# A change to a kernel

A Trainium2 kernel in Tile. Each change is traced through the code before it is run; then its result is given, and at the end why.

## The kernel

This version passes the check below. Parts that the changes do not touch are left out, as marked.

~~~python
import math
from contextlib import ExitStack
import numpy as np
import concourse.bass as bass
from concourse import mybir, bass_isa
F32 = mybir.dt.float32
BF16 = mybir.dt.bfloat16
I32 = mybir.dt.int32
U8 = mybir.dt.uint8
AF = mybir.ActivationFunctionType
ALU = mybir.AluOpType
AX = mybir.AxisListType
PSUM = bass.MemoryType.PSUM
B, T, D = 16, 64, 128
NTOK = B * T
NT = NTOK // 128
E = 8
# ... lines 18 to 43 left out
def _consts():
    p = np.arange(128)
    f = np.arange(128)
    half = (p // 64)[:, None]
# ... lines 48 to 72 left out
    rows = np.repeat(np.eye(E, dtype=np.float32)[:, :, None], 128, axis=2).reshape(E, E * 128)
    return packed, at, np.ascontiguousarray(rows)
def _layout(i):
# ... lines 76 to 110 left out
    def moe(name, wr, br, w1, b1, w2, b2, more=(), sb2=None):
# ... lines 112 to 180 left out
class _Net:
    def __init__(self, ctx, tc, ins, at):
        self.tc, self.nc, self.ins, self.at = tc, tc.nc, ins, at
        self.const = ctx.enter_context(tc.tile_pool(name="const", bufs=1))
# ... lines 185 to 192 left out
    def load(self, name, tag, parts=1, layout=None, pool=None, bufs=None):
        src = self.ins[name]
        rows, n = src.shape
# ... lines 196 to 227 left out
    def tile(self, pool, shape, tag, bufs=None):
        self.n += 1
        kw = {} if bufs is None else {"bufs": bufs}
        return pool.tile(shape, F32, tag=tag, name=f"{tag}_{self.n}", **kw)
# ... lines 232 to 236 left out
    def mm(self, out, lhsT, rhs, start=True, stop=True, **kw):
        self.nc.tensor.matmul(out, lhsT=lhsT, rhs=rhs, start=start, stop=stop, **kw)
# ... lines 239 to 243 left out
        for _ in range(4):
# ... lines 245 to 264 left out
    def to_features(self, ps, src, use, tag="pj"):
# ... lines 266 to 270 left out
    def to_tokens(self, ps, src, h, use, tag="pj"):
        t = self.tile(ps, [128, 4, 128], tag)
        for k in range(4):
            self.nc.tensor.transpose(t[:, k, :], src[:, k * 128:(k + 1) * 128], self.ident)
# ... lines 275 to 277 left out
    def exact_layernorm(self, pool, x):
# ... lines 279 to 318 left out
        def split(v, hi, lo, c, t):
            TS(c, v, SPLIT, None, ALU.mult)
            TT(t, c, v, ALU.subtract)
            TT(hi, c, t, ALU.subtract)
            TT(lo, v, hi, ALU.subtract)
# ... lines 324 to 326 left out
        s, p, hi, lo, c, t = (tiny(k) for k in ("s_s", "s_p", "s_hi", "s_lo", "s_c", "s_t"))
        TT(s, ve, y, ALU.mult)
        for _ in range(2):
            split(s, hi, lo, c, t)
            TT(p, s, s, ALU.mult)
            TT(c, hi, hi, ALU.mult)
            TT(c, c, p, ALU.subtract)
            TT(t, hi, lo, ALU.mult)
            TS(t, t, 2.0, None, ALU.mult)
            TT(c, c, t, ALU.add)
            TT(t, lo, lo, ALU.mult)
# ... lines 338 to 342 left out
        split(s, hi, lo, c, t)
# ... lines 344 to 351 left out
        for i in range(NT):
            sh, sl = hi[:, i:i + 1], lo[:, i:i + 1]
# ... lines 354 to 364 left out
        TS(zero, total, 0.0, None, ALU.is_equal)
        return ln, zero
    def decoder(self):
# ... lines 368 to 370 left out
        with ExitStack() as st:
# ... lines 372 to 378 left out
            with tc.tile_pool(name="d_ex", bufs=1) as ex, tc.tile_pool(name="d_ps", bufs=2, space=PSUM) as ps:
# ... lines 380 to 392 left out
                nc.vector.tensor_scalar(keep, t[:, :NT], 0.5, None, ALU.is_lt)
            with tc.tile_pool(name="d_rs", bufs=2) as rp, tc.tile_pool(name="d_rps", bufs=2, space=PSUM) as ps:
                for t in range(T):
# ... lines 396 to 406 left out
                    nc.vector.tensor_reduce(nm, lg, AX.X, ALU.max, negate=True)
# ... lines 408 to 425 left out
            with tc.tile_pool(name="d_ps2", bufs=2, space=PSUM) as ps:
# ... lines 427 to 440 left out
    def moe(self, name, act, gated=False, shared=False):
        nc, tc = self.nc, self.tc
        w = self.load(name, "moe", parts=8)
        b2 = self.load(name + "_b2", "moe_b2")
# ... lines 445 to 447 left out
        with ExitStack() as st:
# ... lines 449 to 453 left out
            xn = self.tile(pool, [128, NT, D], "xn")
            self.layernorm(x, xn)
            xT = self.tile(pool, [128, NTOK], "xT")
            self.to_features(ps, xn, lambda h, t: self.evac(h, xT[:, h * 512:(h + 1) * 512], t))
# ... lines 458 to 470 left out
            nc.vector.tensor_tensor(ra, other, mine, ALU.is_equal)
            nc.vector.tensor_tensor(ra, ra, before, ALU.mult)
            nc.vector.tensor_tensor(rb, other, mine, ALU.is_gt)
            nc.vector.tensor_tensor(ra, ra, rb, ALU.add)
            cw = self.s([128, NT, E], "cw")
            nc.vector.tensor_reduce(cw, ra, AX.X, ALU.add)
            nc.vector.tensor_scalar(cw, cw, 1.5, None, ALU.is_lt)
            mx = self.s([128, NT], "mx")
            nc.vector.tensor_reduce(mx, lg, AX.X, ALU.max)
# ... lines 480 to 482 left out
            nc.vector.tensor_reduce(mx, cw, AX.X, ALU.add)
# ... lines 484 to 540 left out
            if shared:
                yn = self.tile(pool, [128, NT, D], "xn")
# ... lines 543 to 553 left out
    def softmax(self, sm, S, n, m, scale):
# ... lines 555 to 557 left out
        nc.vector.tensor_reduce(mx, S, AX.X, ALU.max)
# ... lines 559 to 562 left out
        nc.vector.tensor_reduce(su, P, AX.X, ALU.add)
# ... lines 564 to 566 left out
    def perceiver(self):
# ... lines 568 to 570 left out
        with ExitStack() as st:
# ... lines 572 to 576 left out
            xn = self.tile(pool, [128, NT, D], "xn", bufs=2)
            self.layernorm(self.ctx, xn)
# ... lines 579 to 583 left out
            self.to_features(ps, xn, context)
# ... lines 585 to 590 left out
            xl = self.tile(pool, [128, NT, D], "xn", bufs=2)
# ... lines 592 to 656 left out
    def w_cond(self):
        if not hasattr(self, "cond"):
            self.cond = self.const.tile([128, B], F32, tag="cond", name="cond")
# ... lines 660 to 680 left out
    def quant_ffn(self):
# ... lines 682 to 684 left out
        with ExitStack() as st:
# ... lines 686 to 690 left out
            nc.vector.tensor_reduce(sg, gu, AX.X, ALU.max, apply_absolute_value=True)
# ... lines 692 to 701 left out
            nc.vector.tensor_reduce(sd, wd("w"), AX.X, ALU.max, apply_absolute_value=True)
# ... lines 703 to 711 left out
            xn = self.tile(pool, [128, NT, D], "xn")
            self.layernorm(x, xn)
            m = self.s([128, 1], "qm")
            nc.vector.tensor_reduce(m, xn, AX.XY, ALU.max, apply_absolute_value=True)
            sx, rx = self.whole_scale(m, wd("clip_x"), "qx")
            self.quantise(xn, xn, rx)
            xT = self.tile(pool, [128, NTOK], "xT")
            self.to_features(ps, xn, lambda h, t: self.evac(h, xT[:, h * 512:(h + 1) * 512], t))
# ... lines 720 to 732 left out
            nc.vector.tensor_reduce(m[:IQ], hT, AX.XY, ALU.max, apply_absolute_value=True)
# ... lines 734 to 761 left out
    def adaln(self, pool, ps, x, ada, n):
        nc = self.nc
        xn = self.tile(pool, [128, NT, D], "xn")
        self.layernorm(x, xn)
# ... lines 766 to 774 left out
        self.to_features(ps, xn, use)
        return xT
    def rotary(self, pool, ps, wa, wb, src, h, out):
# ... lines 778 to 782 left out
        for wt, table in ((wa, "cos"), (wb, "sin")):
            t = self.tile(ps, [128, 512], "pj")
            self.mm(t, wt, src[:, tok])
# ... lines 786 to 789 left out
    def attend(self, pool, ps, psS, w, names, qsrc, ksrc, Vb, neg, x):
# ... lines 791 to 809 left out
        for qd in range(4):
# ... lines 811 to 819 left out
            for p in range(2):
                for bb in range(2):
                    lb = 2 * p + bb
                    bt = (4 * qd + lb) * T
                    for g in range(4):
                        rows = slice(32 * g, 32 * g + 32)
                        self.mm(S[bb * 64:(bb + 1) * 64, g, p * 256:(p + 1) * 256],
                                qr[rows, bt:bt + T], kx[rows, lb, :, :].rearrange("p j t -> p (j t)"))
# ... lines 828 to 835 left out
            nc.vector.tensor_reduce(mx, flat, AX.X, ALU.max)
# ... lines 837 to 910 left out
    def mha(self, pool, sm, ps, psS, w, s, qsrc, ksrc, x):
# ... lines 912 to 915 left out
        for h in range(2):
            tok = slice(h * 512, (h + 1) * 512)
            oT = self.tile(pool, [128, 8, 512], "oT")
            for c in range(8):
                cs = slice(c * 128, (c + 1) * 128)
                QT, KT = self.tile(sm, [128, 512], "QT"), self.tile(sm, [128, 512], "KT")
                for k, (o, wt, src) in enumerate(((QT, wq, qsrc), (KT, wk, ksrc))):
                    t = self.tile(ps, [128, 512], "pj")
                    self.mm(t, wt[:, cs], src[:, tok])
# ... lines 925 to 953 left out
    def block(self):
# ... lines 955 to 957 left out
        with ExitStack() as st:
# ... lines 959 to 967 left out
            with tc.tile_pool(name="b_psS", bufs=2, space=PSUM) as psS, tc.tile_pool(name="b_sm", bufs=2) as sm:
# ... lines 969 to 972 left out
            with tc.tile_pool(name="b_psf", bufs=4, space=PSUM) as psf:
# ... lines 974 to 992 left out
FIRST = {
# ... lines 994 to 1001 left out
    ),
    "m0": (
        "XoGeMUDARTP/GTSIAfAonTBLEMFHUPdRfYxXV2sB3xneyncvftubxXeddatAkfAupwppoplutgzvaerymmh64an6nFwFAAIFlAbc",
        "aiMyDCMCanJOLUaSip2/8ng6jCg1wi8vdxd5rhxc4q/64yn/yneiCeYMbuvHnuf2hRDEpEKaQgXkw3mUdfoKc/37o9syu06axr08",
        "Fqx8xkoQingdUQKTeXfKNiDJ6jEWENc8G2yusfe/+8+W53m+yd5/2/3vfrvhNDZKXHONUIIXBfJQEFNLCNPGBUNBNYGQ4CbR3vce",
        "ub37vz773+3zhr61+1+///ywkTaV+828qGth6+b43Uj9/g//QK/s83f/tXSKt4",
    ),
    "m2": (
        "yetsvsh+3udKYhQDAIAEZUhLWVMSKtddsHgjlVASDSAJmmXPACAXFYYun3ijZTmd4gViNyLOTbc/uo5/hA8mONRAdIjdjYn8s2i5",
# ... lines 1011 to 1021 stand in the diff
class _Plan:
    HOP = {"PE": 240, "ACT": 130, "DVE": 110, "POOL": 130, "SP": 2500}
    WINDOW, LEVEL, FILL = 3413, 0.42, 213
    def __init__(self):
        self.ops, self.kinds = [], {}
    def buffers(self, kind, tiles, in_order=False):
        self.kinds[kind] = (tiles, in_order)
    def op(self, engine, ns, emit, deps=(), takes=None, on=None, peers=(), table=None, area=None):
        o = _Op()
        o.area = 0.95 * ns if area is None else area
        o.engine, o.ns, o.emit, o.takes, o.table = engine, ns, emit, takes, table
        o.home = o if on is None else on.home
        o.k, o.users, o.slot = len(self.ops), [], None
        flat = lambda ds: [e for d in ds for e in (flat(d) if isinstance(d, (list, tuple)) else (d,))]
        deps = flat(deps)
        deps = list({id(d): d for d in deps if d is not None}.values())
        peers = [d for d in peers if d is not None]
        for d in deps:
            d.users.append((o, True))
        for d in peers:
            d.users.append((o, False))
        o.waits = len(deps) + len(peers)
        o.homes = list({id(d.home): d.home for d in [*deps, *peers, o]}.values())
        self.ops.append(o)
        return o
    def hop(self, o, u):
        return self.HOP[o.engine] if u.engine != o.engine else 40
    def order(self, first):
# ... lines 1050 to 1056 left out
        free = {kind: [0] * len(tiles) for kind, (tiles, _) in self.kinds.items()}
        waiting = {kind: [o for o in ops if o.takes == kind] for kind in self.kinds}
        turn = {kind: 0 for kind in self.kinds}
# ... lines 1060 to 1062 left out
        while can:
            best = None
            for o in can:
                at = max(clock[o.engine], ready[o.k])
                if o.takes is not None:
                    if self.kinds[o.takes][1] and waiting[o.takes][turn[o.takes]] is not o:
                        continue
                    at = max(at, min(free[o.takes]))
# ... lines 1071 to 1076 left out
            if o.takes is not None:
                turn[o.takes] += 1
                f = free[o.takes]
# ... lines 1080 to 1086 left out
            for d in o.homes:
                holds[d.k] -= 1
                freed[d.k] = max(freed[d.k], end + self.HOP[o.engine])
                if not holds[d.k] and d.takes is not None:
                    free[d.takes][slots[d.k]] = freed[d.k]
# ... lines 1092 to 1097 left out
    def fills(self, order, banks):
        freed = {}
        for _, end, o, _ in order:
            for d in o.homes:
                freed[d.k] = max(freed.get(d.k, 0), end + self.HOP[o.engine])
        held = {(kind, s): -1 for kind in banks for s in range(len(self.kinds[kind][0]))}
        out, last, past = {}, 0, []
        for at, end, o, s in order:
            if o.engine == "PE":
                low = at - self.WINDOW
                work = sum(a * min(1, (e - low) / max(e - b, 1)) for b, e, a in past if e > low)
                gap = at - last - 60
# ... lines 1110 to 1114 left out
                idle = [k for k, t in held.items() if t <= last + 60]
                if n > 0 and idle:
                    out[o.k] = n, idle[0]
                    past.append((last, last + n * self.FILL, n * self.FILL))
                past.append((at, end, o.area))
                past = [p for p in past if p[1] > at - 2 * self.WINDOW]
                last = end
            if o.takes in banks:
                held[o.takes, s] = freed[o.k]
        return out
    def run(self, name, fill=None, banks=()):
# ... lines 1126 to 1132 left out
        for _, _, o, s in best:
            if o.k in fills:
                n, (kind, k) = fills[o.k]
                fill(self.kinds[kind][0][k], n)
            if o.takes is not None:
                o.slot = (s, self.kinds[o.takes][0][s])
# ... lines 1139 to 1141 left out
class _Fast(_Net):
    LOW, HIGH = 1e-25, 1e25
    def __init__(self, ctx, tc, ins, at):
        self.tc, self.nc, self.ins, self.at, self.n = tc, tc.nc, ins, at, 0
        nc = self.nc
        self.const = ctx.enter_context(tc.tile_pool(name="const", bufs=1))
# ... lines 1148 to 1151 left out
        rows = ins["x"].rearrange("p (i d) -> p i d", d=D)
        for h in range(2):
            nc.sync.dma_start(out=self.x[:, h * 4:(h + 1) * 4, :], in_=rows[:, h * 4:(h + 1) * 4, :])
        self.later, self.loaded = [], {}
    def load_rest(self, first):
        nc, src = self.nc, self.ins["consts"]
# ... lines 1158 to 1160 left out
        c = self.const.tile([128, end], F32, tag="consts", name="consts_sb")
# ... lines 1162 to 1164 left out
        nc.scalar.dma_start(out=c[:, :few], in_=src[:, :few])
# ... lines 1166 to 1173 left out
        self.ctxT = self.const.tile([128, NTOK], F32, tag="ctxT", name="ctxT_sb")
        for h in range(2):
            half = slice(h * 512, (h + 1) * 512)
            nc.scalar.dma_start(out=self.ctxT[:, half], in_=self.ins["ctxT"][:, half])
        nc.sync.dma_start(out=t[:, most:], in_=w0[:, most:rest])
        nc.sync.dma_start(out=c[:, cut:], in_=src[:, cut:end])
        nc.sync.dma_start(out=o, in_=w0[:, rest:ends])
        nc.sync.dma_start(out=c[:, few:cut], in_=src[:, few:cut])
        self.scan = c[:, cut:]
        self.minus_half = self.const.tile([128, NT], F32, tag="minus_half", name="minus_half")
# ... lines 1184 to 1189 stand in the diff
        t = t[:, 0, :] if len(t.shape) == 3 else t
        for _ in range(n):
            self.mm(t, self.units[:, :128], self.units)
    def mm4(self, out, lhsT, rhs, start=True, stop=True, **kw):
        for k in range(4):
            rows = slice(32 * k, 32 * k + 32)
            self.mm(out[rows, :], lhsT[:, rows], rhs, start, stop, **kw)
    def watch(self, k, r, *which):
# ... lines 1198 to 1221 stand in the diff
    def home(self, tag, pool):
        return self.moew if tag in ("moe", "moe_b2") else self.wide if tag == "wd" else pool
    def load(self, name, tag, parts=1, layout=None, pool=None, bufs=None):
        if name in self.loaded:
            return self.loaded.pop(name)
        return super().load(name, tag, parts, layout, self.home(tag, pool), bufs)
    def begin_later(self, src, t, a, b, parts):
        nc = self.nc
        if isinstance(parts, int):
            step = -(-(b - a) // parts)
            parts = [(k, min(b, k + step)) for k in range(a, b, step)]
        for k, e in parts:
            def begin(gate, k=k, e=e):
                if gate is not None:
                    nc.gpsimd.tensor_copy(t[:, k:k + 1], gate[:t.shape[0]])
                nc.sync.dma_start(out=t[:, k:e], in_=src[:, k:e])
            self.later.append(begin)
    def load_later(self, name, tag, parts=1, pool=None):
        src = self.ins[name]
        t = self.home(tag, pool).tile(list(src.shape), F32, tag=tag, name=f"{name}_sb")
        self.begin_later(src, t, 0, src.shape[1], parts)
        at = self.at.get(name)
        self.loaded[name] = t if at is None else lambda part: t[:, at[part][0]:at[part][1]]
# ... lines 1245 to 1258 left out
    def exact_zero(self, pool, x, zero):
        nc, todo = self.nc, []
        def later(f):
            return lambda *a: todo.append(lambda: f(*a))
        TT, TS, STT = (later(f) for f in (
# ... lines 1264 to 1302 left out
        def split(v, hi, lo, c, t, halves=1):
            each(TS, c, v, SPLIT, None, ALU.mult, halves=halves)
            each(TT, t, c, v, ALU.subtract, halves=halves)
            each(TT, hi, c, t, ALU.subtract, halves=halves)
            each(TT, lo, v, hi, ALU.subtract, halves=halves)
        y, a = tiny("s_y"), tiny("s_a")
        TS(y.bitcast(I32), ve.bitcast(I32), -0.5, 1597463007.0, ALU.mult, ALU.add)
        for _ in range(4):
# ... lines 1311 to 1316 left out
        s, p, hi, lo, c, t = (tiny(k) for k in ("s_s", "s_p", "s_hi", "s_lo", "s_c", "s_t"))
        TT(s, ve, y, ALU.mult)
        for _ in range(2):
            split(s, hi, lo, c, t)
            TT(p, s, s, ALU.mult)
            TT(c, hi, hi, ALU.mult)
            TT(c, c, p, ALU.subtract)
            TT(t, hi, lo, ALU.mult)
            TS(t, t, 2.0, None, ALU.mult)
            TT(c, c, t, ALU.add)
            TT(t, lo, lo, ALU.mult)
# ... lines 1328 to 1332 left out
        split(s, hi, lo, c, t)
        rs = tiny("s_r")
        later(nc.vector.reciprocal)(rs, s)
# ... lines 1336 to 1341 left out
        for i in range(NT):
            sh, sl = hi[:, i:i + 1], lo[:, i:i + 1]
# ... lines 1344 to 1353 left out
        TS(zero, total, 0.0, None, ALU.is_equal)
        return todo
    def decoder(self):
# ... lines 1357 to 1359 left out
        with ExitStack() as st:
# ... lines 1361 to 1383 left out
            self.load_later("m0", "moe", cuts)
            for _ in range(3):
                self.later.pop(0)(None)
            self.load_later("m0_bd", "moe_b2")
            for name, tag, parts in (("w1", "w1", 4), ("wd", "wd", 1), ("gu3", "gu3", 1)):
                self.load_later(name, tag, parts, self.wide)
# ... lines 1390 to 1440 left out
            rows = lambda h: E2[:, h * 4:(h + 1) * 4, :].rearrange("p i d -> p (i d)")
# ... lines 1442 to 1450 left out
            nc.vector.tensor_copy(rows(0), cbs[0])
# ... lines 1452 to 1454 left out
            nc.scalar.copy(rows(1), cbs[1])
# ... lines 1456 to 1460 left out
            def pause():
                if spare:
                    spare.pop(0)()
            for t in range(T):
# ... lines 1465 to 1495 left out
                if todo:
                    for _ in range(-(-len(todo) // (T - 7 - t))):
                        todo.pop(0)()
                elif t == T - 7:
                    self.mm4(su[:, 32:32 + NT], self.c("tri"), zero)
                    nc.vector.tensor_scalar(keep, su[:, 32:32 + NT], 0.5, None, ALU.is_lt)
# ... lines 1502 to 1509 left out
            for begin in self.later:
                begin(H[:, 0, T - 1:T])
        self.x = self.new_x()
    def decoder_end(self, kind):
        nc, plan, ends = self.nc, self.plan, []
        for q in range(4):
# ... lines 1516 to 1526 left out
            t = plan.op("PE", 850, project, takes=kind, area=213)
            ends.append(plan.op("DVE", 760, add, [t], on=t))
        return ends
    def plan_buffers(self, plan, pool):
        def buffers(kind, n, shape, in_order=False, where=pool):
            plan.buffers(kind, [self.tile(where, shape, f"{kind}{k}") for k in range(n)], in_order)
        return buffers
    NORM = (("nq", 6, [128, 2, 16]), ("xn", 4, [128, 2, D]))
    def moe(self, name, act, gated=False, shared=False):
        nc, tc = self.nc, self.tc
        w = self.load(name, "moe", parts=8)
        bd = self.load(name + "_bd", "moe_b2")
# ... lines 1539 to 1542 left out
        with ExitStack() as st:
# ... lines 1544 to 1551 left out
            for kind, n, shape in self.NORM:
                buffers(kind, n, shape)
# ... lines 1554 to 1568 left out
            half = lambda a, h: a[:, h * 4:(h + 1) * 4]
            xTs, lgs = [], []
            ends = self.decoder_end("pj") if name == "m0" else [None] * 4
            for h in range(2):
# ... lines 1573 to 1576 left out
                        return [plan.op("DVE", 420, lambda _: nc.vector.tensor_copy(o, i()), [t])]
                    return [plan.op("ACT", 380, lambda _: nc.scalar.copy(o, i()), [t])]
                xTs.append(self.half_norm(half(x0, h), ends[2 * h:2 * h + 2], copy, "tp"))
            for h in range(2):
# ... lines 1581 to 1583 left out
                def logits(_, h=h, t=t):
                    v = t.slot[1][:, :4 * E].rearrange("p (i e) -> p i e", e=E)
                    if "br" in self.at[name]:
                        nc.vector.tensor_tensor(
                            half(lg, h), v, w("br").unsqueeze(1).to_broadcast([128, 4, E]), ALU.add)
                    else:
                        nc.vector.tensor_copy(half(lg, h), v)
# ... lines 1591 to 1596 left out
            for h in range(2):
                tok = slice(h * 512, (h + 1) * 512)
                acc = tile([128, 4, D], f"acc{h}") if shared else half(x, h)
                last = None
                for e in ([E] if shared else []) + list(range(E)):
                    n = 2 if e == E else 4
                    H = plan.op("SP", 0, lambda _: None, [xTs[h]], "H", peers=[before])
# ... lines 1604 to 1615 left out
                    y = plan.op("SP", 0, lambda _: None, gs[:1], "y")
# ... lines 1617 to 1623 left out
                    def weigh(y, j, e=e, h=h, acc=acc, first=last is None):
                        for k in (2 * j, 2 * j + 1):
                            i = h * 4 + k
                            at = NT * E if e == E else i * E + e
                            src, g = y[:, k * 128:(k + 1) * 128], cw[:, at:at + 1]
                            if first and shared:
                                nc.vector.tensor_scalar(acc[:, k, :], src, g, None, ALU.mult)
                            else:
                                nc.vector.scalar_tensor_tensor(
                                    acc[:, k, :], src, g, x0[:, i, :] if first else acc[:, k, :], ALU.mult, ALU.add)
                    last = [plan.op("DVE", 650, lambda y, j=j, weigh=weigh: weigh(y, j), [
                        *downs[2 * j:2 * j + 2], None if e == E else route, last and last[j]], on=y)
                        for j in range(2)]
                    if e == 1:
                        t = plan.op("PE", 870, lambda t, h=h: self.mm(t, cT, bd[:, h * 512:(h + 1) * 512]), [cTo], "tp")
                        o = plan.op("DVE", 690, lambda _, t=t, acc=acc: nc.vector.tensor_tensor(
                            acc.rearrange("p k d -> p (k d)"), acc.rearrange("p k d -> p (k d)"), t.slot[1], ALU.add),
                            [t, last])
                        last = [o, o]
                if shared:
                    wide = [128, 4, D]
                    row = lambda n: w(n).unsqueeze(1).to_broadcast(wide)
                    base = plan.op("POOL", 1060, lambda _, h=h: nc.gpsimd.tensor_tensor(
                        half(x, h), half(x0, h), row("ln_b"), ALU.add), ends[2 * h:2 * h + 2])
                    for k in range(2):
                        n = self.quarter_norm(acc, k, last[k])
                        two = lambda a, k=k: a[:, 2 * k:2 * k + 2, :]
                        g = plan.op("DVE", 420, lambda t: nc.vector.tensor_tensor(t, t, two(row("ln_g")), ALU.mult),
# ... lines 1652 to 1657 stand in the diff
    def route(self, tile, lg, cw, deps):
        nc, plan = self.nc, self.plan
        four, three = [128, NT, E, E], [128, NT, E]
        mine, other = lg.unsqueeze(3).to_broadcast(four), lg.unsqueeze(2).to_broadcast(four)
        before = self.c("before").rearrange("p (e f) -> p e f", e=E).unsqueeze(1).to_broadcast(four)
        ra, rb, mx, ex = tile(four, "rank_a"), tile(four, "rank_b"), tile([128, NT], "mx"), tile(three, "ex")
        def top(_):
            nc.vector.tensor_reduce(mx, lg, AX.X, ALU.max)
            nc.vector.tensor_tensor(ex, lg, mx.unsqueeze(2).to_broadcast(three), ALU.subtract)
        a = plan.op("DVE", 450, top, deps)
        exp = plan.op("ACT", 200, lambda _: nc.scalar.activation(ex, ex, AF.Exp), [a], table="exp")
        def ties(_):
            nc.vector.tensor_tensor(ra, other, mine, ALU.is_equal)
            nc.vector.tensor_tensor(ra, ra, before, ALU.mult)
        def ranks(_):
            nc.vector.tensor_tensor(rb, other, mine, ALU.is_gt)
            nc.vector.tensor_tensor(ra, ra, rb, ALU.add)
        def best(_):
            nc.vector.tensor_reduce(cw, ra, AX.X, ALU.add)
            nc.vector.tensor_scalar(cw, cw, 1.5, None, ALU.is_lt)
        def weights(_):
            nc.vector.tensor_tensor(cw, cw, ex, ALU.mult)
            nc.vector.tensor_reduce(mx, cw, AX.X, ALU.add)
# ... lines 1681 to 1686 left out
    def heads_buffers(self, plan, pool, ps, many):
# ... lines 1688 to 1700 left out
        for kind, k, shape in self.NORM:
            buffers(kind, k, shape)
    def heads_half(self, h, x, wq, wk, wv, wo, inv, q, ks, vs, many, bias, top):
        nc, plan, n = self.nc, self.plan, 8 if many else 4
# ... lines 1705 to 1707 left out
        oT = plan.op("SP", 0, lambda _: None, [q[0]], "oT")
        oTs, S = [], None
        def project(wt, src, cs):
            return lambda t: self.mm(t, wt[:, cs], src())
# ... lines 1712 to 1717 left out
        for c in range(8):
            cs = slice(c * 128, (c + 1) * 128)
            B_ = plan.op("SP", 0, lambda _: None, [], "QKV", peers=[oT])
            t = plan.op("PE", 870, project(wq, q[1], cs), [q[0]], "pj", peers=[B_])
            qk = [plan.op("ACT", 600, copy("ACT", t, lambda B_=B_: B_.slot[1][:, 0:512]), [t], on=B_)]
            for g, (kdep, src) in enumerate(ks):
                t = plan.op("PE", 870, project(wk, src, cs), [kdep], "pj", peers=[B_])
# ... lines 1725 to 1742 left out
            if many or c % 2 == 0:
                S = plan.op("SP", 0, lambda _: None, qk, "S")
# ... lines 1745 to 1785 left out
                On = plan.op("DVE", 720, lambda t, Ov=Ov, iv=iv: nc.vector.tensor_tensor(
                    t.rearrange("p (a i v) -> p a i v", a=2, i=4), Ov()[:, :, :, 0:64],
                    iv.unsqueeze(3).to_broadcast([128, 2, 4, 64]), ALU.mult), [r, O], "On")
# ... lines 1789 to 1796 left out
        y = plan.op("SP", 0, lambda _: None, oTs[:1], "pj")
# ... lines 1798 to 1806 left out
            adds.append(plan.op("DVE", 420, lambda t, cut=cut: nc.vector.tensor_tensor(
                flat[:, cut], flat[:, cut], t[:, cut], ALU.add), [*ys[2 * k:2 * k + 2], top], on=y))
# ... lines 1809 to 1852 left out
    def quant_weights(self, pool):
        nc, plan = self.nc, self.plan
        wd, gu = self.load("wd", "wd"), self.load("gu3", "gu3", pool=self.wide).rearrange("p (n d) -> p n d", d=D)
        tile = lambda shape, tag, where=pool, dt=F32: where.tile(shape, dt, tag=tag, name=tag)
        self.guT = tile([128, 2, 4 * IQ], "guT", self.const, BF16)
        self.dT = tile([128, 3, D], "dT", self.const, BF16)
        self.sdrow = tile([128, D], "sdrow", self.const)
        self.qs = q = tile([128, 40], "qs", self.const)
# ... lines 1861 to 1872 left out
        def scales(_):
            nc.vector.tensor_reduce(q[:, 0:6], gu, AX.X, ALU.max, apply_absolute_value=True)
# ... lines 1875 to 1881 left out
        o = plan.op("DVE", 920, lambda _: nc.vector.tensor_tensor(
            gu, gu, rg[:, 0:6].unsqueeze(2).to_broadcast(wide), ALU.mult), [o])
        o = plan.op("DVE", 530, lambda _: nc.vector.tensor_scalar(gu, gu, MAGIC, None, ALU.add), [o])
# ... lines 1885 to 1892 left out
        def scale(_):
            nc.vector.tensor_reduce(q[:, 8:9], wd("w"), AX.X, ALU.max, apply_absolute_value=True)
# ... lines 1895 to 1901 left out
        o = plan.op("DVE", 400, lambda _: nc.vector.tensor_scalar(dq, wd("w"), rg[:, 6:7], MAGIC, ALU.mult, ALU.add), [o])
# ... lines 1903 to 1914 left out
    def quant_groups(self, x):
        nc, plan, q = self.nc, self.plan, self.qs
        half = lambda h: x[:, h * 4:(h + 1) * 4, :]
        def scale(m, n, a, clip):
            o = plan.op("DVE", 150, lambda _: nc.vector.tensor_reduce(
                q[:, a:a + 1], q[:, m[0]:m[0] + n], AX.X, ALU.max), m[1])
# ... lines 1921 to 1927 left out
        ns = [self.quarter_norm(half(h), k, None) for h in range(2) for k in range(2)]
        for j, n in enumerate(ns):
            buf = n[0].home
            ns[j].append(plan.op("DVE", 420, lambda _, j=j, buf=buf: nc.vector.tensor_reduce(
                q[:, 10 + j:11 + j], buf.slot[1], AX.XY, ALU.max, apply_absolute_value=True), n[:2]))
# ... lines 1933 to 1942 left out
        X = t
        sg = plan.op("DVE", 150, lambda _: nc.vector.tensor_scalar(
            q[:, 20:26], q[:, 0:6], q[:, 16:17], None, ALU.mult), [sx])
        xq = []
        for h in range(2):
            o = plan.op("DVE", 700, lambda a, h=h: nc.vector.tensor_scalar(
                a, X.slot[1][:, h, :], q[:, 17:18], MAGIC, ALU.mult, ALU.add), [sx, xts[2 * h], xts[2 * h + 1]], "qr")
            o = plan.op("DVE", 380, lambda a: nc.vector.tensor_scalar(
                a, a, MAGIC + 127.0, MAGIC - 128.0, ALU.min, ALU.max), [o], on=o)
# ... lines 1952 to 1954 left out
        for h in range(2):
            H = plan.op("SP", 0, lambda _: None, [xq[h]], "qx")
            for c, n in enumerate(self.ROWS):
# ... lines 1958 to 1976 left out
                o = plan.op("DVE", 750, lambda a, v=v, n=n, c=c, u=banks[1], s=s: nc.vector.scalar_tensor_tensor(
                    v(a)[:n], u()[:n], q[:n, 23 + c:24 + c], s.slot[1][:n], ALU.mult, ALU.mult), [pair[-1], s], on=H)
                m = plan.op("DVE", 620, lambda a, v=v, n=n, k=place: nc.vector.tensor_reduce(
                    q[:n, 26 + k:27 + k], v(a)[:n], AX.X, ALU.max, apply_absolute_value=True), [o], on=H)
# ... lines 1981 to 1984 left out
        for h in range(2):
            Q = plan.op("SP", 0, lambda _: None, [sh], "P")
# ... lines 1987 to 1989 left out
                o = plan.op("DVE", 420, lambda a, v=v, n=n: nc.vector.tensor_scalar(
                    v(a)[:n], v(a)[:n], q[:n, 37:38], MAGIC, ALU.mult, ALU.add), [sh], on=H)
                o = plan.op("DVE", 380, lambda a, v=v, n=n: nc.vector.tensor_scalar(
                    v(a)[:n], v(a)[:n], MAGIC + 127.0, MAGIC - 128.0, ALU.min, ALU.max), [o], on=H)
# ... lines 1994 to 1997 left out
            for k in range(2):
# ... lines 1999 to 2006 left out
                y = plan.op("DVE", 420, lambda a, k=k, t=t: nc.vector.scalar_tensor_tensor(
                    a, t.slot[1][:, k * 256:(k + 1) * 256].rearrange("p (i d) -> p i d", d=D), q[:, 36:37],
                    self.sdrow.unsqueeze(1).to_broadcast([128, 2, D]), ALU.mult, ALU.mult), [o], "On")
                xk = half(h)[:, 2 * k:2 * k + 2, :]
                ends.append(plan.op("DVE", 350, lambda _, y=y, xk=xk: nc.vector.tensor_tensor(
                    xk, xk, y.slot[1], ALU.add), [y]))
        return [ends[:2], ends[2:]]
    def block(self):
# ... lines 2015 to 2018 left out
        with ExitStack() as st:
# ... lines 2020 to 2031 left out
            tops, firsts = [], []
            for h in range(2):
# ... lines 2034 to 2037 left out
                tops.append([o for _, o in qs])
            for s in (1, 2):
                for h in range(2):
                    xh = x[:, h * 4:(h + 1) * 4, :]
                    xT = self.adaln_half(xh, ada, s - 1, h, tops[h], firsts[h] if s == 1 else None)
                    own = lambda xT=xT: xT[0].home.slot[1]
                    kdep, kT = (xT, own) if s == 1 else (None, lambda h=h: ctxT[:, h * 512:(h + 1) * 512])
                    tops[h] = self.heads_half(
# ... lines 2046 to 2048 left out
                        False, w(f"bor{s}"), tops[h])
            for h in range(2):
                self.glu_half(w, h, x[:, h * 4:(h + 1) * 4, :], x0, ada, tops[h])
# ... lines 2052 to 2055 left out
    def glu_half(self, w, h, x, x0, ada, top):
        nc, plan = self.nc, self.plan
# ... lines 2058 to 2063 left out
        G = plan.op("SP", 0, lambda _: None, [xT], "G")
# ... lines 2065 to 2070 left out
            gs.append(plan.op("DVE", 700, lambda a, c=c, ta=ta: nc.vector.scalar_tensor_tensor(
                a[:, c, :], ta.slot[1], f1b[:, c:c + 1], a[:, c, :], ALU.add, ALU.mult), [g, ta], on=G))
# ... lines 2073 to 2079 left out
        nc, plan = self.nc, self.plan
# ... lines 2081 to 2085 left out
            adds.append(plan.op("DVE", 420, lambda _, cut=cut: nc.vector.tensor_tensor(
                flat[:, cut], flat[:, cut], t.slot[1][:, cut], ALU.add), [o, base]))
        return adds
    LPARTS = (("l_a", "ada", "adab"), ("l_s", "q", "o"), ("l_q", "cq", "co"), ("l_k", "ck", "cv"), ("l_f", "f1", "f2r"))
    def layers(self):
# ... lines 2091 to 2093 left out
        with ExitStack() as st:
# ... lines 2095 to 2102 left out
            for (kind, a, b), n in zip(self.LPARTS, (2, 1, 1, 2, 1)):
                buffers(kind, n, [128, at[b][1] - at[a][0]], True)
            for kind, n, shape in (
# ... lines 2106 to 2109 left out
            ):
                buffers(kind, n, shape, kind == "ada")
            self.plan, self.inv = plan, self.tile(pool, [128, NL, 2, 2, 64], "inv")
            self.keep, self.fresh = [], {}
            for k, n in (("s", 1), ("c", 2)):
# ... lines 2115 to 2118 left out
                nc.vector.tensor_scalar(m8, m8, -1.0, 1.0, ALU.mult, ALU.add)
                self.keep.append(m8)
                for h in range(2):
                    buffers(f"kr{k}{h}", n, [128, 512], True)
                    vs = [self.tile(pool, [128, 8, 8, 18], f"V{k}{h}{v}") for v in range(n)]
                    def fresh(V, h=h, m8=m8):
                        nc.gpsimd.memset(V, 0.0)
                        for c in range(2):
                            nc.gpsimd.tensor_tensor(
                                V[:, :, :, 16 + c], self.c("par2")[:, c:c + 1].unsqueeze(1).to_broadcast([128, 8, 8]),
# ... lines 2129 to 2134 stand in the diff
            qs = [[self.quarter_norm(x0[:, h * 4:(h + 1) * 4, :], k, ends[h][k], True, xs[h]) for k in range(2)]
                  for h in range(2)]
            tops = [[o for _, o in qs[h]] for h in range(2)]
            for n in range(NL):
                w = self.layer_loads(n)
                kv = [self.keys_values(w, "c", None, lambda h=h: ctxT[:, h * 512:(h + 1) * 512], h) for h in range(2)]
                ada = self.layer_adapt(w)
                for h in range(2):
                    tops[h] = self.attend_half(w, "s", n, h, xs[h], ada, None, tops[h],
                                               [q for q, _ in qs[h]] if n == 0 else None)
                for h in range(2):
# ... lines 2146 to 2151 stand in the diff
        self.x = out
    def layer_loads(self, n):
        nc, plan, at, src = self.nc, self.plan, self.at["l"], self.ins[f"l{n}"]
        loads = []
# ... lines 2156 to 2162 stand in the diff
                if lo <= a and b <= hi:
                    return o, lambda: o.slot[1][:, a - lo:b - lo]
        return part
    def layer_adapt(self, w):
        nc, plan, cond = self.nc, self.plan, self.w_cond()
        load, ada = w("ada")
        _, adab = w("adab")
        def project(t):
            for k in range(6):
                self.mm(t[:, k * B:(k + 1) * B], ada()[:, k * 128:(k + 1) * 128], cond)
        a = plan.op("SP", 0, lambda _: None, takes="ada")
# ... lines 2174 to 2181 left out
    def quarter_norm(self, x, k, top, twice=False, out=None):
        nc, plan = self.nc, self.plan
# ... lines 2184 to 2216 left out
        n = plan.op("ACT", 480, lambda t: scaled("ACT", 0, at, t[:, 0, :]), [rs], "xn")
# ... lines 2218 to 2222 left out
    def half_features(self, ns, use, kind="pj"):
        plan, t, ops = self.plan, None, []
        for k, n in enumerate(ns):
# ... lines 2226 to 2229 left out
            o = plan.op("PE", 450, transpose, n, None if k else kind, on=t, peers=[t], area=213)
# ... lines 2231 to 2233 left out
    def half_norm(self, x, tops, use, kind="pj"):
        return self.half_features([self.quarter_norm(x, k, tops[k]) for k in range(2)], use, kind)
    def adapted(self, take, scale, shift, ada=None):
        nc, plan, home = self.nc, self.plan, []
        def use(k, psum, t):
# ... lines 2239 to 2244 left out
            def one(a):
# ... lines 2246 to 2249 left out
            o = plan.op("DVE", 420, both if ada == "same" else one, [t, None if ada == "same" else ada],
# ... lines 2251 to 2257 left out
    def adaln_half(self, x, ada, n, h, tops, ns=None):
        bs = slice(h * 8, (h + 1) * 8)
        part = lambda k: lambda: ada.home.slot[1][:, k, bs]
        ns = ns or [self.quarter_norm(x, k, tops[k]) for k in range(2)]
        return self.half_features(ns, self.adapted("xT", part(2 * n), part(2 * n + 1), ada))
    def rotary_half(self, w, names, src, dep, take, peers=()):
        nc, plan = self.nc, self.plan
        wide = [128, 8, T]
        view = lambda a: a.rearrange("p (b t) -> p b t", t=T)
        u = plan.op("SP", 0, lambda _: None, [w(names[0])[0], dep], "u", peers=peers)
        us = []
        for k, (name, table) in enumerate(zip(names, ("cos", "sin"))):
            load, wt = w(name)
            t = plan.op("PE", 870, lambda t, wt=wt: self.mm(t, wt(), src()), [load, dep], "pj", peers=[u, *peers])
            us.append(plan.op("DVE", 690, lambda u, t=t, k=k, table=table: nc.vector.tensor_tensor(
                view(u[:, k, :]), view(t.slot[1]), self.c(table).unsqueeze(1).to_broadcast(wide), ALU.mult),
                [t], on=u))
        return plan.op("POOL", 1280, lambda r: nc.gpsimd.tensor_tensor(
            r, u.slot[1][:, 0, :], u.slot[1][:, 1, :], ALU.add), us, take)
    def keys_values(self, w, kind, dep, src, h):
        nc, plan = self.nc, self.plan
        c = "" if kind == "s" else "c"
        fresh = self.fresh[kind, h]
        V = plan.op("SP", 0, lambda _: None, takes=f"V{kind}{h}")
        kr = self.rotary_half(w, (c + "k", c + "ks"), src, dep, f"kr{kind}{h}", [V])
        load, wv = w(c + "v")
        def values(t):
            for b in range(8):
                for j in range(2):
                    self.mm(t[j * 64:(j + 1) * 64, b * 64:(b + 1) * 64], src()[:, b * T:(b + 1) * T],
                            wv().rearrange("p (c j v) -> p j c v", j=2, v=8)[:, j])
        t = plan.op("PE", 970, values, [load, dep], "pj", peers=[V])
        keep = self.keep["sc".index(kind)][:, h * 8:(h + 1) * 8]
# ... lines 2291 to 2295 left out
        fresh = [fresh.pop(0)] if fresh else []
        return kr, [plan.op("DVE", 690, lambda V, j=j: place(V, j), [t, *fresh], on=V) for j in range(2)]
    def attend_half(self, w, kind, n, h, x, ada, kv, top, ns=None):
        nc, plan = self.nc, self.plan
        i = "sc".index(kind)
        c = "" if kind == "s" else "c"
        xT = self.adaln_half(x, ada, i, h, top, ns)
        src = lambda: xT[0].home.slot[1]
        qr = self.rotary_half(w, (c + "q", c + "qs"), src, xT, "qr")
        kr, Vs = self.keys_values(w, kind, xT, src, h) if kv is None else kv
# ... lines 2306 to 2313 left out
        qx = plan.op("SP", 0, lambda _: None, [qr], "qx")
        qxs = [plan.op("ACT" if j == 3 else "DVE", 730 if j == 3 else 530, lambda t, j=j: copy(t, j), [qr], on=qx,
                       peers=[qx]) for j in (3, 0, 1, 2)]
        O = plan.op("SP", 0, lambda _: None, [kr] + qxs, "O")
        def scores(S, p):
            for bb in range(2):
                b = 2 * p + bb
                tok = slice(b * T, (b + 1) * T)
                for h2 in range(2):
                    for g in range(4):
                        rows = slice(32 * g, 32 * g + 32)
                        at = (b * 2 + h2) * 128
                        self.mm(S[h2 * 64:(h2 + 1) * 64, g, bb * 128:(bb + 1) * 128],
                                kr.slot[1][rows, tok], qx.slot[1][rows, at:at + 128])
# ... lines 2328 to 2364 left out
            adds.append(plan.op("DVE", 420, lambda _, xv=xv, t=t: nc.vector.tensor_tensor(
                xv, xv, t.slot[1][:, :256], ALU.add), [t]))
        return adds
    def ffn_half(self, w, h, x, ada, top, last):
        nc, plan = self.nc, self.plan
# ... lines 2370 to 2375 left out
        if last is not None:
            xb = plan.op("POOL", 1060, lambda _: nc.gpsimd.tensor_tensor(
                x, x, last[:, h * 4:(h + 1) * 4, :], ALU.add), [xb])
        hs = []
        ps = [plan.op("SP", 0, lambda _: None, [xT, load], "P") for _ in range(2)]
# ... lines 2381 to 2393 left out
STAGES = (
    lambda n: n.decoder(),
    lambda n: n.moe("m0", AF.Gelu, gated=True, shared=True),
    lambda n: n.perceiver(),
    lambda n: n.quant_ffn(),
    lambda n: n.layers(),
    lambda n: n.moe("m2", AF.Relu),
    lambda n: n.block(),
    lambda n: n.moe("m3", AF.Gelu),
)
GROUPS = ((0, 1, 2, 3), (4,), (5, 6), (7,))
def _program(tc, ins, at, out, stages=range(8)):
    rows = out.rearrange("(i p) d -> p i d", p=128)
# ... lines 2407 to 2412 stand in the diff
                with tc.tile_pool(name="tail", bufs=1) as net.tail:
                    with tc.tile_pool(name="first", bufs=1) as first:
                        net.load_rest(first)
                        run((0,))
                    run((1,))
            run((2, 3))
        with tc.tile_pool(name="moew1", bufs=1) as net.moew:
            run((4,))
# ... lines 2421 to 2427 stand in the diff
    with tc.If(r > 0), ExitStack() as ctx:
        net = _Net(ctx, tc, ins, at)
        for g, group in enumerate(GROUPS):
            with tc.tile_pool(name=f"again{g}", bufs=1) as net.wide:
                for k in group:
                    if k in stages:
                        STAGES[k](net)
        nc.sync.dma_start(out=rows, in_=net.x)
def kernel(**inputs):
# ... lines 2437 to 2442 left out
    for name, a in arrays.items():
        a = np.ascontiguousarray(a)
        feed[f"in_{name}"] = a
        ins[name] = nc.dram_tensor(f"in_{name}", a.shape, mybir.dt.from_np(a.dtype), kind="ExternalInput").ap()
    out = nc.dram_tensor("out_x", (NTOK, D), F32, kind="ExternalOutput").ap()
# ... lines 2448 to 2451 left out
~~~

## The check

Each version is built for the chip and then run in the instruction-level simulator with its race detector on. The run must end, and the outputs must be finite and agree with the reference within bounds. A version can fail by a data race, a semaphore race, a deadlock, NaN or inf, wrong values, a read of memory that it has not written, or a refusal by the build. The simulator fills memory that was never written with NaN and refuses most reads of bytes that still belong to an earlier tile. Tile gives a tile its slot at its first write; tiles of one tag take their slots in the order in which the code first writes them, while other ready work may be reordered; a deadlock over slots is found when the kernel is built.

## Change 1, to the kernel above

~~~diff
--- before.py
+++ after.py
@@ -1011,11 +1011,6 @@
         "45555z6z62wzv6Y1aTeUyA4q54x4X2/09++m+uzXty2+kdM1EupHvGtxv66rPwa3T25yk4str677gIyoewvjq2236o/nWQFxWrbx",
         "ssw4/PVbVGBqYDfnU/ew95szgwlLWvbMoPUlpXJfVotaqReq8eTmoiJHDMMHHdym/640//ymz/v0nsb6TkPxnbmey6/nQhS0dW6k",
     ),
-    "m3": (
-        "yetsvsh+3udKYhQDAIAEZUhLWVMSKtddsHgjlVASDSAJmmXPACAXFYYun3ijZTmd4gViNyLOTbc/uo5/hA8mONRAdIjdjYn8s2i5",
-        "45555z6z62wzv6Y1aTeUyA4q54x4X2/09++m+uzXty2+kdM1EupHvGtxv66rPwa3T25yk4str677gIyoewvjq2236o/nWQFxWrbx",
-        "ssw4/PVbVGBqYDfnU/ew95szgwlLWvbMoPUlpXJfVotaqReq8eTmoiJHDMMHHdym/640//ymz/v0nsb6TkPxnbmey6/nQhS0dW6k",
-    ),
 }
 class _Op:
     __slots__ = ("engine", "ns", "emit", "takes", "table", "area", "home", "users", "homes", "tail", "waits", "slot", "k")
@@ -1184,6 +1179,9 @@
         nc.gpsimd.memset(self.minus_half, -0.5)
         self.extremes = self.const.tile([128, 2, 8], F32, tag="extremes", name="extremes")
         nc.gpsimd.memset(self.extremes, 1.0)
+        self.fine = self.const.tile([128, 20], F32, tag="fine", name="fine")
+        self.one = self.const.tile([128, 1], F32, tag="one", name="one")
+        nc.gpsimd.memset(self.one, 1.0)
         self.units = self.const.tile([128, 512], BF16, tag="units", name="units")
         nc.gpsimd.memset(self.units, 1.0)
     def fill(self, t, n):
@@ -1198,24 +1196,25 @@
         for j in which or (0, 1):
             self.nc.vector.tensor_reduce(
                 self.extremes[:, j, k:k + 1], r, AX.X if len(r.shape) == 2 else AX.XY, (ALU.max, ALU.min)[j])
+    def settle(self, k, x, dep):
+        nc, plan = self.nc, self.plan
+        plan.op("SP", 600, lambda _: nc.sync.dma_start(out=self.rows[:, 2 * k:2 * k + 2, :], in_=x), [dep])
+        def finite(z):
+            nc.vector.tensor_scalar(z, x, 0.0, 0.0, ALU.mult, ALU.is_equal)
+            nc.vector.tensor_reduce(self.fine[:, k:k + 1], z, AX.XY, ALU.min)
+        plan.op("DVE", 650, finite, [dep], "xn")
+        if k:
+            return
+        def within(_):
+            nc.vector.tensor_scalar(self.fine[:, 4:12], self.extremes[:, 0, :], self.HIGH, None, ALU.is_lt)
+            nc.vector.tensor_scalar(self.fine[:, 12:20], self.extremes[:, 1, :], self.LOW, None, ALU.is_gt)
+        plan.op("DVE", 350, within)
     def out_of_range(self):
         nc, tc = self.nc, self.tc
         with tc.tile_pool(name="check", bufs=1) as pool, tc.tile_pool(name="check_ps", bufs=1, space=PSUM) as ps:
-            z = self.tile(pool, [128, NT, D], "z")
-            nc.vector.tensor_scalar(z, self.x, 0.0, None, ALU.mult)
-            nc.vector.tensor_scalar(z, z, 0.0, None, ALU.is_equal)
-            m = self.tile(pool, [128, 2], "m")
-            nc.vector.tensor_reduce(m[:, 0:1], z, AX.XY, ALU.min)
-            a = self.tile(pool, [128, 2, 8], "a")
-            nc.vector.tensor_scalar(a[:, 0, :], self.extremes[:, 0, :], self.HIGH, None, ALU.is_lt)
-            nc.vector.tensor_scalar(a[:, 1, :], self.extremes[:, 1, :], self.LOW, None, ALU.is_gt)
-            nc.vector.tensor_reduce(m[:, 1:2], a, AX.XY, ALU.min)
-            g = self.tile(pool, [128, 1], "g")
-            nc.vector.tensor_reduce(g, m, AX.X, ALU.min)
-            one = self.tile(pool, [128, 1], "one")
-            nc.gpsimd.memset(one, 1.0)
-            t = self.tile(ps, [1, 1], "t")
-            self.mm(t, g, one)
+            g, t = self.tile(pool, [128, 1], "g"), self.tile(ps, [1, 1], "t")
+            nc.vector.tensor_reduce(g, self.fine, AX.X, ALU.min)
+            self.mm(t, g, self.one)
             bad = self.small.tile([1, 1], I32, tag="bad", name="bad", bufs=1)
             nc.vector.tensor_scalar(bad, t, 127.5, None, ALU.is_lt)
         return bad
@@ -1652,6 +1651,9 @@
                                     n, on=n[0])
                         plan.op("DVE", 420, lambda _, h=h, n=n, two=two: nc.vector.tensor_tensor(
                             two(half(x, h)), two(half(x, h)), n[0].slot[1], ALU.add), [g, base])
+                if name == "m3":
+                    for j in range(2):
+                        self.settle(2 * h + j, half(x, h)[:, 2 * j:2 * j + 2, :], last[j])
             with tc.manual_schedule(engines=None):
                 plan.run(name, fill=self.fill, banks=("pj", "y"))
         self.x = x
@@ -2129,6 +2131,8 @@
                                 m8[:, h * 8:(h + 1) * 8].unsqueeze(2).to_broadcast([128, 8, 8]), ALU.mult)
                     self.fresh[k, h] = [plan.op("POOL", 1600, lambda _, V=V, f=fresh: f(V)) for V in vs]
                     plan.buffers(f"V{k}{h}", vs, True)
+            self.load_later("m2", "moe", 8)
+            self.load_later("m2_bd", "moe_b2")
             ctxT = self.ctxT
             xs = [out[:, h * 4:(h + 1) * 4, :] for h in range(2)]
             ends = self.quant_groups(x0)
@@ -2146,6 +2150,9 @@
                     tops[h] = self.attend_half(w, "c", n, h, xs[h], ada, kv[h], tops[h])
                 for h in range(2):
                     tops[h] = self.ffn_half(w, h, xs[h], ada, tops[h], x0 if n == NL - 1 else None)
+                for _ in range(3 if n else 0):
+                    if self.later:
+                        plan.op("SP", 1500, lambda _, begin=self.later.pop(0): begin(None), tops)
             with tc.manual_schedule(engines=None):
                 plan.run("layers", fill=self.fill, banks=("pj", "S", "O"))
             self.watch(0, self.inv.rearrange("p n k h t -> p (n k h t)"))
@@ -2156,7 +2163,7 @@
         for kind, a, b in self.LPARTS:
             lo, hi = at[a][0], at[b][1]
             loads.append((lo, hi, plan.op(
-                "SP", 600, lambda t, lo=lo, hi=hi: nc.sync.dma_start(out=t, in_=src[:, lo:hi]), takes=kind)))
+                "SP", 2 * (hi - lo), lambda t, lo=lo, hi=hi: nc.sync.dma_start(out=t, in_=src[:, lo:hi]), takes=kind)))
         def part(name):
             a, b = at[name]
             for lo, hi, o in loads:
@@ -2407,6 +2414,7 @@
     nc = tc.nc
     with ExitStack() as ctx:
         net = _Fast(ctx, tc, ins, at)
+        net.rows = rows
         run = lambda ks: [STAGES[k](net) for k in ks if k in stages]
         with tc.tile_pool(name="wide0", bufs=1) as net.wide:
             with tc.tile_pool(name="moew0", bufs=1) as net.moew:
@@ -2421,7 +2429,6 @@
             with tc.tile_pool(name="wide1", bufs=1) as net.wide:
                 run((5, 6))
             run((7,))
-        nc.sync.dma_start(out=rows, in_=net.x)
         bad = net.out_of_range()
         r = nc.values_load(bad[0:1, 0:1], min_val=0, max_val=1,
                            skip_runtime_bounds_check_because="it is a comparison's result")
~~~

### Trace

1. The hunks, in order.
 - FIRST loses its "m3" entry.
 - `load_rest` adds `fine` [128,20] and `one` [128,1] in `const`, with `one` memset to 1.0.
 - `settle` is new. It holds an SP store into `self.rows`, a DVE op taking an "xn" buffer, and a DVE op `within`. `out_of_range` shrinks to reduce, matmul and compare.
 - `moe` calls `settle` for "m3" only.
 - `layers` calls `load_later` for m2 and m2_bd (tags "moe" and "moe_b2") and adds SP ops that pop `self.later`.
 - `layer_loads` changes an estimated duration.
 - `_program` sets `net.rows` and loses the final store.

2. FIRST. "m3" had the same strings as "m2". With `settle`, the m3 plan gains 4 SP ops, 4 finite ops and one `within`, 9 in all, so an order recorded for the old op count would no longer fit. The m2 plan gains none, since `if name == "m3"` is false there, so its strings stay usable. The lookup in `run` is left out. Stages such as "layers" also pass their names to `run`, and the printed keys do not show whether each has an entry. Nothing shown says that an absent key is an error.

3. `fine`: is every column written before `nc.vector.tensor_reduce(g, self.fine, AX.X, ALU.min)` reads all 20? `settle` receives k = 2h+j.
 - h=0, j=0 gives k=0; h=0, j=1 gives 1; h=1, j=0 gives 2; h=1, j=1 gives 3. Each writes column k.
 - `within` runs only for k=0, because of `if k: return`, and writes 4:12 and 12:20.
 4+8+8 = 20, so the tile is complete. All stages run by default, so m3 is always built before `out_of_range`.

4. `one` is memset on GpSimd in SBUF. The matmul has lhsT g [128,1], rhs one [128,1] and output [1,1] in PSUM, the same shapes as the removed code. GpSimd touches no PSUM. The product is a count of good partitions, and `bad` is its comparison with 127.5.

5. The finite test. `tensor_scalar(z, x, 0.0, 0.0, ALU.mult, ALU.is_equal)` fuses two old instructions, in the argument order that quant_weights also uses. z is an "xn" buffer [128,2,D] from NORM, and x is `half(x, h)[:, 2*j:2*j+2, :]`, also [128,2,128]. The reduce over XY gives [128,1], matching `fine[:, k:k+1]`. For finite x, 0·x is ±0 and equals 0, so the flag is 1.

6. Does each store carry final data? For m3, `shared` is false, so `acc = half(x, h)`. `weigh` with j writes k in (2j, 2j+1), the rows that settle(2h+j) stores. After e==1, `last=[o,o]`, and e=2..7 rebuild `last[j]` on top of it. The calls stand after the expert loop, so `[dep]` is the e=7 weigh. The destination is `rows[:, 2k:2k+2]`: k=0 gives i 0-1, k=3 gives i 6-7. The source index 4h+2j equals 2k. The four stores are disjoint and cover all 8 groups. The Trainium skill's DMA page says that DMAs on one queue are not ordered in completion, which is harmless for disjoint rows. The later store under `tc.If(r > 0)` overwrites the same DRAM, as it did after the single store; Tile tracks that access pair.

7. `within` has no deps in the plan, so it may be emitted at the start of the m3 plan. Could it read `extremes` unwritten? `nc.gpsimd.memset(self.extremes, 1.0)` fills all of it, and 1.0 is within 1e-25 and 1e25. A `watch` emitted in m3 after it would be missed, which weakens only the fallback decision and leaves the fast output untouched. The hardware order between it and an earlier `watch` comes from Tile's tracking of the tile.

8. Slots in m3. The settle ops depend on `last[j]`, whose home is a "y" slot, so y is held until the store and the finite op are planned. Neither needs a further y slot. The finite op needs one "xn" of 4 and is its own last user. No cycle of holds appears.

9. The m2 load. `home("moe")` returns `self.moew`, which is "moew1" when run((4,)) executes, and that pool stays open through stages 5, 6 and 7. So the tile outlives its reads in m2. `load` then finds the name in `loaded` and pops it, the path that m0 and m0_bd already take through this same `moe`. The "moe" tag's next tile, m3's, follows m2's in code order.

10. Are all m2 parts issued? `load_later("m2","moe",8)` appends at most 8 begins and m2_bd appends 1, making 9. The loop pops `3 if n else 0`: none at n=0, then 3 at each of n=1, 2, 3. With NL=4 that is 9 exactly. NL is not printed. With fewer layers the last parts would remain unwritten.

11. Is `self.later` empty on entry to `layers`? The decoder ends with `for begin in self.later: begin(H[:, 0, T - 1:T])`, which does not clear the list. Stale entries would be popped first, writing to tiles of closed pools and starving m2. Whether the step loop pops them all, or something clears the list, is in left-out lines (1465 to 1495, 1502 to 1509 and others). The exact 9 fits an empty list; the printed lines prove neither.

12. Binding: `begin=self.later.pop(0)` is evaluated as the plan is built, and the op calls `begin(None)`, so no gate copy occurs and only the SP DMA is issued. `tops` is a list of lists, which `flat` accepts. Program order puts these writes before m2's matmuls, and Tile adds the waits.

13. Space: the m2 tile coexists with the layers' pools, in `moew1`, a pool that was already open beside them before the change. The widths of m2 and of the layer weights are not printed, so no total can be formed. `const` growth is small.

14. `2 * (hi - lo)` changes only the planner's estimate. Buffers are still given out by the same simulation, and emission follows its order, so data dependencies are unaffected.

15. Weighing. No certain fault appears in the printed lines. The riskiest new access is m2's weights being read from a tile filled by popped begins; `for _ in range(3 if n else 0)` closes it with 9 pops, provided NL is 4 and the list starts empty. Should that fail, the first symptom would be unwritten or foreign memory. A space refusal is the second remaining risk. The forecast is a pass.

Verdict before the run: it passes the check (chance of passing: 75 in 100).

### Result

The version deadlocked.

~~~text
DeadlockException: Deadlock detected!
  line 2455, in kernel: with _tile.TileContext(nc) as tc:
~~~

## Trying a fix

Step 11 found it. The `DeadlockException` at line 2455 is cut to no slot name; likely the pops take the decoder's issued begins, rewriting tiles of closed pools and never writing m2. An empty list must be supplied where `layers` starts queueing, which covers every earlier stage.

~~~diff
--- before.py
+++ after.py
@@ -2132,4 +2132,5 @@
                     self.fresh[k, h] = [plan.op("POOL", 1600, lambda _, V=V, f=fresh: f(V)) for V in vs]
                     plan.buffers(f"V{k}{h}", vs, True)
+            self.later = []
             self.load_later("m2", "moe", 8)
             self.load_later("m2_bd", "moe_b2")
~~~

With the list emptied first, the pops hand out only m2's at most eight parts and m2_bd's one, all into the open pool moew1, so no closed tile is touched and m2 is written before its matmuls. What remains open is NL, which must be 4 for nine pops, and the space that the m2 tile shares with the layers' pools. Both look designed for, so a pass is likely. Chance of passing: 82 in 100.

The patched version passed the check.

The run confirms that leftovers in `self.later` caused the deadlock and that NL and space were no obstacle to passing; the patched version was not run on a chip. The patch cures the fault and gives up nothing. The try guessed at left-out lines: "never writing m2" needs at least as many leftovers as there are pops. "NL, which must be 4" is false: with `if self.later:`, a larger NL also gives nine pops.

## Why change 1 failed

The deciding rule comes from the code: `for begin in self.later` calls the entries but does not empty the list, and a later `self.later.pop(0)` hands out the oldest entries first. m2's entries are appended behind whatever the decoder left. How many leftovers there were, and which accesses formed the blocked pair, is not shown. Before the change the leftovers were harmless, because no printed line popped the list after the decoder.

On a chip. The build stops while the instructions are being ordered, so no program exists and nothing reaches a chip.

The trace in hindsight. Step 11 reached the right place and named both consequences of a list that is not cleared. It then kept this only as a proviso for step 15, because "The exact 9 fits an empty list". A count that fits the intention says nothing about the list's state.

The printed code leaned the other way. The decoder's final loop exists to issue entries still in the list, and `self.x = self.new_x()` follows it directly, with no reset.

Step 10's nine pops rest on an assumed NL of 4; if the list is empty before m2's entries go in, any NL of at least 4 gives them. Step 9 checked that m2's tile outlives its reads, but not which entries the pops would take. Step 12 took the popped entries to be m2's, so its "Program order puts these writes before m2's matmuls" does not hold for parts that stale entries pushed out of the pops. Step 15 expected unwritten or foreign memory as the first symptom; the build stopped with a deadlock instead.

To carry over. When a change reuses a work list from an earlier stage, check that the list is empty before the new entries go in, whether the earlier stage removes its entries or the new one resets the list. Iterating over it is not enough, and a leftover closure may still write a tile of a closed pool.
